# Credit-style pre-charge of the x1 and x2 output-buffer semaphores, with their waits restated, and removal of an unused helper on the scalar engine

A Trainium2 kernel in raw Bass, reviewed for correctness before it was run.

## The reference

~~~python
import numpy as np
import jax
import jax.numpy as jnp
def _softmax(x, axis=-1):
    return jax.nn.softmax(x, axis=axis)
def _gelu(x):
    return jax.nn.gelu(x, approximate=True)
def _silu(x):
    return jax.nn.silu(x)
def _sigmoid(x):
    return jax.nn.sigmoid(x)
def _layernorm(x, axis=-1, eps=1e-05):
    m = jnp.mean(x, axis=axis, keepdims=True)
    v = jnp.var(x, axis=axis, keepdims=True)
    return (x - m) / jnp.sqrt(v + eps)
def _scatter_add(tgt, idx, src, axis=0):
    return tgt.at[idx].add(src)
def _segment_sum(src, seg, n):
    return jax.ops.segment_sum(src, seg, n)
kernel_name = 'mk_flamingo_gated_d1_seqx_r4_f7a218'
def setup_inputs(seed: int=0):
    np.random.seed(seed)
    _w = jnp.asarray
    def _rec_inputs():
        import jax
        import jax.numpy as jnp
        _rk = jax.random.key(seed)
        x = 0.002226 + 0.9996 * jax.random.normal(jax.random.fold_in(_rk, 1), (16, 112, 256), jnp.float32)
        _lenS = 112 - jax.random.randint(jax.random.fold_in(_rk, 7), (16,), 0, max(1, 112 // 4) + 1, jnp.int32)
        _lenS2 = 375 - jax.random.randint(jax.random.fold_in(_rk, 8), (16,), 0, max(1, 375 // 4) + 1, jnp.int32)
        _ctx_1024P = jax.random.normal(jax.random.fold_in(_rk, 11), (16, 16, 256), jnp.float32)
        _ctx_1024c = jax.random.dirichlet(jax.random.fold_in(_rk, 511), 0.3 * jnp.ones((16,), jnp.float32), (16, 375))
        _ctx_1024t = jnp.einsum('bsk,bkd->bsd', _ctx_1024c, _ctx_1024P)
        _ctx_1024t = _ctx_1024t * jax.lax.rsqrt(jnp.mean(jnp.square(_ctx_1024t)) + 1e-12) * 0.953939
        ctx_1024 = -7.10856e-05 + 0.999911 * (_ctx_1024t + 0.3 * jax.random.normal(jax.random.fold_in(_rk, 611), (16, 375, 256), jnp.float32))
        _validS = jnp.arange(112)[None, :] < _lenS[:, None]
        _validS2 = jnp.arange(375)[None, :] < _lenS2[:, None]
        _causal = jnp.tril(jnp.ones((112, 112), dtype=bool))
        mask_BxS2_bk0 = jnp.logical_not(jnp.broadcast_to(_validS2[:, :], (16, 375)))
        _g = jax.random.normal(jax.random.fold_in(_rk, 9001), (2, 1), jnp.float32)
        _g = jnp.sign(_g) * jnp.maximum(jnp.abs(_g), 1.0) + (_g == 0) * 1.0
        g_xattn = _g[0]
        g_ffn = _g[1]
        return (x, ctx_1024, mask_BxS2_bk0, g_xattn, g_ffn)
    x, ctx_1024, mask_BxS2_bk0, g_xattn, g_ffn = _rec_inputs()
    def _L0_xattn_setup():
        import jax, jax.numpy as jnp
        import numpy as np
        DIM, DIM_HEAD, HEADS, SCALE = (256, 64, 8, 8.0)
        INNER = DIM_HEAD * HEADS
        LN_EPS = 1e-05
        L2_EPS = 1e-12
        def layer_norm(x, w, b):
            mu = jnp.mean(x, axis=-1, keepdims=True)
            var = jnp.mean(jnp.square(x - mu), axis=-1, keepdims=True)
            return (x - mu) * jax.lax.rsqrt(var + LN_EPS) * w + b
        def l2norm(t):
            n = jnp.sqrt(jnp.sum(jnp.square(t), axis=-1, keepdims=True))
            return t / jnp.maximum(n, L2_EPS)
        key = jax.random.key(seed)
        ks = jax.random.split(key, 8)
        b, n, m = (8, 2048, 64)
        x = jax.random.normal(ks[0], (b, n, DIM), dtype=jnp.float32)
        latents = jax.random.normal(ks[1], (b, m, DIM), dtype=jnp.float32)
        mask = jax.random.randint(ks[2], (b, n), 0, 2) > 0
        Wq = jax.random.normal(ks[3], (DIM, INNER), dtype=jnp.float32) * DIM ** (-0.5)
        Wkv = jax.random.normal(ks[4], (DIM, 2 * INNER), dtype=jnp.float32) * DIM ** (-0.5)
        Wo = jax.random.normal(ks[5], (INNER, DIM), dtype=jnp.float32) * INNER ** (-0.5)
        return {'x': x, 'latents': latents, 'mask': mask, 'ln_x_w': jnp.ones((DIM,)), 'ln_x_b': jnp.zeros((DIM,)), 'ln_l_w': jnp.ones((DIM,)), 'ln_l_b': jnp.zeros((DIM,)), 'Wq': Wq, 'Wkv': Wkv, 'q_scale': jnp.ones((DIM_HEAD,)), 'k_scale': jnp.ones((DIM_HEAD,)), 'Wo': Wo, 'ln_o_w': jnp.ones((DIM,)), 'ln_o_b': jnp.zeros((DIM,))}
    _L0_xattn_all = _L0_xattn_setup()
    _L0_xattn_in = {k: v for k, v in _L0_xattn_all.items() if k in ('ln_x_w', 'ln_x_b', 'ln_l_w', 'ln_l_b', 'Wq', 'Wkv', 'q_scale', 'k_scale', 'Wo', 'ln_o_w', 'ln_o_b')}
    del _L0_xattn_all
    def _L0_ffn_setup():
        import jax, jax.numpy as jnp
        import numpy as np
        B, L, H, E, FF, C = (4, 512, 256, 8, 1024, 2)
        key = jax.random.key(seed)
        ks = jax.random.split(key, 6)
        s = 0.02
        return {'x': jax.random.normal(ks[0], (B, L, H), dtype=jnp.float32), 'Wg': jax.random.normal(ks[1], (H, E), dtype=jnp.float32) * s, 'W1': jax.random.normal(ks[2], (E, H, FF), dtype=jnp.float32) * s, 'b1': jnp.zeros((E, FF), dtype=jnp.float32), 'W2': jax.random.normal(ks[3], (E, FF, H), dtype=jnp.float32) * s, 'b2': jnp.zeros((E, H), dtype=jnp.float32)}
    _L0_ffn_all = _L0_ffn_setup()
    _L0_ffn_in = {k: v for k, v in _L0_ffn_all.items() if k in ('Wg', 'W1', 'b1', 'W2', 'b2')}
    del _L0_ffn_all
    return {'x': x, 'ctx_1024': ctx_1024, 'mask_BxS2_bk0': mask_BxS2_bk0, 'g_xattn': g_xattn, 'g_ffn': g_ffn, 'L0_xattn_ln_x_w': _L0_xattn_in['ln_x_w'], 'L0_xattn_ln_x_b': _L0_xattn_in['ln_x_b'], 'L0_xattn_ln_l_w': _L0_xattn_in['ln_l_w'], 'L0_xattn_ln_l_b': _L0_xattn_in['ln_l_b'], 'L0_xattn_Wq': _L0_xattn_in['Wq'], 'L0_xattn_Wkv': _L0_xattn_in['Wkv'], 'L0_xattn_q_scale': _L0_xattn_in['q_scale'], 'L0_xattn_k_scale': _L0_xattn_in['k_scale'], 'L0_xattn_Wo': _L0_xattn_in['Wo'], 'L0_xattn_ln_o_w': _L0_xattn_in['ln_o_w'], 'L0_xattn_ln_o_b': _L0_xattn_in['ln_o_b'], 'L0_ffn_Wg': _L0_ffn_in['Wg'], 'L0_ffn_W1': _L0_ffn_in['W1'], 'L0_ffn_b1': _L0_ffn_in['b1'], 'L0_ffn_W2': _L0_ffn_in['W2'], 'L0_ffn_b2': _L0_ffn_in['b2']}
def reference(x, ctx_1024, mask_BxS2_bk0, g_xattn, g_ffn, L0_xattn_ln_x_w, L0_xattn_ln_x_b, L0_xattn_ln_l_w, L0_xattn_ln_l_b, L0_xattn_Wq, L0_xattn_Wkv, L0_xattn_q_scale, L0_xattn_k_scale, L0_xattn_Wo, L0_xattn_ln_o_w, L0_xattn_ln_o_b, L0_ffn_Wg, L0_ffn_W1, L0_ffn_b1, L0_ffn_W2, L0_ffn_b2):
    import jax
    import jax.numpy as jnp
    def _L0_xattn_ref(x, latents, mask, ln_x_w, ln_x_b, ln_l_w, ln_l_b, Wq, Wkv, q_scale, k_scale, Wo, ln_o_w, ln_o_b):
        import jax, jax.numpy as jnp
        import numpy as np
        DIM, DIM_HEAD, HEADS, SCALE = (256, 64, 8, 8.0)
        INNER = DIM_HEAD * HEADS
        LN_EPS = 1e-05
        L2_EPS = 1e-12
        def layer_norm(x, w, b):
            mu = jnp.mean(x, axis=-1, keepdims=True)
            var = jnp.mean(jnp.square(x - mu), axis=-1, keepdims=True)
            return (x - mu) * jax.lax.rsqrt(var + LN_EPS) * w + b
        def l2norm(t):
            n = jnp.sqrt(jnp.sum(jnp.square(t), axis=-1, keepdims=True))
            return t / jnp.maximum(n, L2_EPS)
        b, n, _ = x.shape
        m = latents.shape[1]
        x = layer_norm(x, ln_x_w, ln_x_b)
        latents = layer_norm(latents, ln_l_w, ln_l_b)
        q = latents @ Wq
        kv_input = jnp.concatenate([x, latents], axis=1)
        kv = kv_input @ Wkv
        k, v = jnp.split(kv, 2, axis=-1)
        def to_heads(t):
            return t.reshape(t.shape[0], t.shape[1], HEADS, DIM_HEAD).transpose(0, 2, 1, 3)
        q, k, v = map(to_heads, (q, k, v))
        q = l2norm(q) * q_scale
        k = l2norm(k) * k_scale
        sim = jnp.einsum('bhid,bhjd->bhij', q, k) * SCALE
        full_mask = jnp.concatenate([mask, jnp.ones((b, m), dtype=bool)], axis=1)[:, None, None, :]
        max_neg = -jnp.finfo(sim.dtype).max
        sim = jnp.where(full_mask, sim, max_neg)
        attn = jax.nn.softmax(sim.astype(jnp.float32), axis=-1).astype(sim.dtype)
        out = jnp.einsum('bhij,bhjd->bhid', attn, v)
        out = out.transpose(0, 2, 1, 3).reshape(b, m, INNER)
        return layer_norm(out @ Wo, ln_o_w, ln_o_b)
    def _L0_ffn_ref(x, Wg, W1, b1, W2, b2):
        import jax, jax.numpy as jnp
        import numpy as np
        B, L, H, E, FF, C = (4, 512, 256, 8, 1024, 2)
        b, l, h = x.shape
        e = Wg.shape[1]
        n = b * l
        k = min(max(int(n * C / e), 1), n)
        xt = x.reshape(n, h)
        S = jax.nn.sigmoid(xt @ Wg).T
        G, I = jax.lax.top_k(S, k)
        ex = xt[I]
        hid = jax.nn.gelu(jnp.einsum('ekh,ehf->ekf', ex, W1) + b1[:, None, :], approximate=False)
        out = (jnp.einsum('ekf,efh->ekh', hid, W2) + b2[:, None, :]) * G[..., None]
        new_x = jnp.zeros_like(xt).at[I.reshape(-1)].add(out.reshape(-1, h))
        return new_x.reshape(b, l, h)
    x = x + jnp.tanh(g_xattn[0]) * _L0_xattn_ref(ctx_1024, _layernorm(x, axis=-1), mask_BxS2_bk0, L0_xattn_ln_x_w, L0_xattn_ln_x_b, L0_xattn_ln_l_w, L0_xattn_ln_l_b, L0_xattn_Wq, L0_xattn_Wkv, L0_xattn_q_scale, L0_xattn_k_scale, L0_xattn_Wo, L0_xattn_ln_o_w, L0_xattn_ln_o_b)
    x = x + jnp.tanh(g_ffn[0]) * _L0_ffn_ref(_layernorm(x, axis=-1), L0_ffn_Wg, L0_ffn_W1, L0_ffn_b1, L0_ffn_W2, L0_ffn_b2)
    return x
_drawn_inputs = setup_inputs
def setup_inputs(seed=0):
    import zlib
    import numpy as np
    out = dict(_drawn_inputs(seed))
    spreads = {'L0_xattn_ln_x_w': (1.0, 0.2),
     'L0_xattn_ln_x_b': (0.0, 0.1),
     'L0_xattn_ln_l_w': (1.0, 0.2),
     'L0_xattn_ln_l_b': (0.0, 0.1),
     'L0_xattn_q_scale': (1.0, 0.2),
     'L0_xattn_k_scale': (1.0, 0.2),
     'L0_xattn_ln_o_w': (1.0, 0.2),
     'L0_xattn_ln_o_b': (0.0, 0.1),
     'L0_ffn_b1': (0.0, 0.343),
     'L0_ffn_b2': (0.0, 0.1)}
    factors = {}
    for name, (base, spread) in spreads.items():
        noise = np.random.default_rng([zlib.crc32(name.encode()), seed]).standard_normal(out[name].shape)
        drawn = base * np.exp(spread * noise) if base else spread * noise
        out[name] = jnp.asarray(drawn.astype(out[name].dtype))
    for name, factor in factors.items():
        out[name] = (out[name] * factor).astype(out[name].dtype)
    return out
~~~

## The kernel before

This version passed the check below.

Parts that the change does not touch are left out, as marked.

~~~python
from contextlib import ExitStack
import concourse.bass as bass
from concourse import mybir
ALU = mybir.AluOpType
ACT = mybir.ActivationFunctionType
AX = mybir.AxisListType
F32 = mybir.dt.float32
BF16 = mybir.dt.bfloat16
F16 = mybir.dt.float16
I32 = mybir.dt.int32
U32 = mybir.dt.uint32
U8 = mybir.dt.uint8
P = 128
LN_EPS = 1e-5
L2_EPS = 1e-12
SCALE = 8.0
MASKED = 1e30
MIN_START = 3e38
SIGMOID_ONE = 17.328680
ABOVE = 100000.0
class Slot:
    def __init__(self, half, par, batches, steady=False):
# ... lines 23 to 29 left out
    def at(self, k):
        return self.s + k, (self.par + k) % 2, self.half + (self.par + k) // 2
def flamingo_block_kernel(
    nc, x, ctx_1024, mask, g_xattn, g_ffn, ln_x_w, ln_x_b, ln_l_w, ln_l_b, Wq, Wkv, q_scale, k_scale,
    Wo, ln_o_w, ln_o_b, Wg, W1, b1, W2, b2, out,
):
    B, S, D = x.shape
    M = ctx_1024.shape[1]
    DH = q_scale.shape[0]
    INNER = Wq.shape[1]
    H = INNER // DH
    E, _, FF = W1.shape
    KD = D // P
    KI = INNER // P
    KF = FF // P
    R = 3
    CP = M // R
    KEYS = M + S
    KT = 4
    KR = (KEYS + KT - 1) // KT
    KP = KR * KT
    TOK = B * S
    CAP = TOK * 2 // E
    ST = CAP // S
    assert CP * R == M and ST * S == CAP and B * E == P and KEYS < 512
    tokens = nc.dram_tensor("tokens_scratch", [TOK, D], F32).ap()
    out_rows = out.rearrange("b t d -> (b t) d")
    T_ORDER = ("xT0", "xT1", "x2T", "kT0", "gate", "oT", "kT1", "kT2", "kT3", "qT")
    def t_present(slot):
        return [n for n in T_ORDER if (slot.tail if n == "oT" else slot.gate if n in ("x2T", "gate") else slot.project)]
    FIRST = [Slot(-1, 0, B), Slot(-1, 1, B), Slot(0, 0, B), Slot(0, 1, B)]
    LOOP = (1, B // 2 - 1)
    LAST = [Slot(B // 2 - 1, 0, B), Slot(B // 2 - 1, 1, B), Slot(B // 2, 0, B), Slot(B // 2, 1, B)]
    START2 = sum(len(t_present(s)) for s in FIRST)
    def t_number(slot, name):
# ... lines 65 to 69 left out
        else:
            before = START2 + sum(len(t_present(Slot(s // 2, s % 2, B))) for s in range(2, slot.s))
        return before + names.index(name) + 1
    T_ALL = t_number(LAST[-1], "gate")
    def wait_for(eng, sem, count):
        if isinstance(count, int) and count <= 0:
            return
        eng.wait_ge(sem, count)
    def run_slots(eng, do):
# ... lines 79 to 85 left out
    with ExitStack() as stack:
        def sb(name, shape, dt=F32):
            return stack.enter_context(nc.sbuf_tensor(name, shape, dt))
        def ps(name, shape, dt=F32):
            return stack.enter_context(nc.psum_tensor(name, shape, dt))
        def sem(name):
            return stack.enter_context(nc.semaphore(name))
# ... lines 93 to 136 left out
        V = sb("V", [P, 2, KT, INNER])
# ... lines 138 to 191 left out
        tok_i = sb("tok_i", [S, B * E], I32)
        slots_i = sb("slots_i", [S, CAP], I32)
        slots16 = sb("slots16", [S, CAP], F16)
        onehot = V[0:S, :, :, :].rearrange("s a t n -> s (a t n)").bitcast(BF16)[:, 0:B * CAP].rearrange(
            "s (b c) -> s b c", b=B)
        idx_f = sb("idx_f", [S, ST])
# ... lines 198 to 200 left out
        ex = sb("ex", [S, 2, ST, D])
        exT = sb("exT", [P, KD, CAP])
        w1 = sb("w1", [P, 2, KD, FF])
        w2 = sb("w2", [P, 2, KF, D])
        b1_rows = sb("b1_rows", [E * KF, P])
        b1T = sb("b1T", [P, E * KF])
        b2_all = sb("b2_all", [S, E, D])
        hidT = kT[:, :, :, :].rearrange("p a c k -> p (a c k)")[:, 0:KF * CAP].rearrange("p (f c) -> p f c", f=KF)
        y_b = sb("y_b", [S, ST, D])
        y = sb("y", [S, 2, ST, D])
        bankS = ps("bankS", [P, 2, 512])
        bankP = ps("bankP", [P, 2, 512])
        bankT = ps("bankT", [P, 512])
        bankK = ps("bankK", [P, 512])
# ... lines 215 to 221 left out
        mask_in = sem("mask_in")
        x1_out = [sem("x1_out0"), sem("x1_out1")]
        x2_out = [sem("x2_out0"), sem("x2_out1")]
        w_in = [sem("w_in0"), sem("w_in1")]
        ex_in = [sem("ex_in0"), sem("ex_in1")]
# ... lines 227 to 237 left out
        eps_done, eps2_done = sem("eps_done"), sem("eps2_done")
        zc_mul, zc_done, zl_mul, zl_done = sem("zc_mul"), sem("zc_done"), sem("zl_mul"), sem("zl_done")
        t_full, t_free = sem("t_full"), sem("t_free")
        k_full, k_free = sem("k_full"), sem("k_free")
        sq_done, ss_done, max_done, rn_done = sem("sq_done"), sem("ss_done"), sem("max_done"), sem("rn_done")
        v_full, v_free = sem("v_full"), sem("v_free")
        nm_done = sem("nm_done")
        s_full, neg_done, exp_done = sem("s_full"), sem("neg_done"), sem("exp_done")
        p_full, p_free = sem("p_full"), sem("p_free")
        pv_done = sem("pv_done")
        rden_done, on_done = sem("rden_done"), sem("on_done")
        wo_full, wo_stat, wo_mv, wo_eps, wo_rstd, wo_free = (
            sem(n) for n in ("wo_full", "wo_stat", "wo_mv", "wo_eps", "wo_rstd", "wo_free"))
        yw_done, yb_done, x1_done = sem("yw_done"), sem("yb_done"), sem("x1_done")
        g_stat, g_mv, g_eps, g_rstd, x2_done = (sem(n) for n in ("g_stat", "g_mv", "g_eps", "g_rstd", "x2_done"))
        v_step = sem("v_step")
        score_full = sem("score_full")
        counted, totalled = sem("counted"), sem("totalled")
        eqT_full, eqT_copied, prefix_full = sem("eqT_full"), sem("eqT_copied"), sem("prefix_full")
        chosen_full, chosenT_copied, place_full = sem("chosen_full"), sem("chosenT_copied"), sem("place_full")
        tied_done, eq_done, chosen_done = sem("tied_done"), sem("eq_done"), sem("chosen_done")
        sig_done = sem("sig_done")
        b1_full, b1_done = sem("b1_full"), sem("b1_done")
        hot_done, id_full, idx_done = sem("hot_done"), sem("id_full"), sem("idx_done")
        ext_full, ext_free = sem("ext_full"), sem("ext_free")
        h_full, h_free = sem("h_full"), sem("h_free")
        y_full, y_free, y_done = sem("y_full"), sem("y_free"), sem("y_done")
        v_exp, gate_sum = sem("v_exp"), sem("gate_sum")
        N_SMALL = 15
        block = stack.enter_context(nc.Block())
        @block.sync
        def _(sp):
            def load_raw(slot, k):
                b, par, n = slot.at(k)
                wait_for(sp, z0_done, b - 1)
                wait_for(sp, xn_done, b - 1)
                sp.dma_start(ctx_in[:, par, :, :], ctx_1024[b].rearrange("(p r) d -> p r d", r=R)).then_inc(raw_in[par], 16)
                sp.dma_start(x_in[:, par, :], x[b]).then_inc(raw_in[par], 16)
            def load_res(slot, k):
                b, par, n = slot.at(k)
                wait_for(sp, x1_done, b - 1)
                sp.dma_start(x_res[:, par, :], x[b]).then_inc(res_in[par], 16)
            start = Slot(0, 0, B)
            load_raw(start, 0)
            for n, row in enumerate((ln_x_w, ln_x_b)):
                sp.dma_start(ctx_w[:, n, :], row.partition_broadcast(P)).then_inc(small_in, 16)
            for n, row in enumerate((ln_l_w, ln_l_b)):
                sp.dma_start(lat_w[:, n, :], row.partition_broadcast(P)).then_inc(small_in, 16)
            sp.dma_start(wkv[:, :, :], Wkv.rearrange("(k p) n -> p k n", p=P)).then_inc(wkv_in, 16)
            load_raw(start, 1)
            sp.dma_start(wq[:, :, :], Wq.rearrange("(k p) n -> p k n", p=P)).then_inc(wq_in, 16)
            for n, row in enumerate((ln_o_w, ln_o_b)):
                sp.dma_start(o_w[:, n, :], row.partition_broadcast(P)).then_inc(small_in, 16)
            for n, g in enumerate((g_xattn, g_ffn)):
                sp.dma_start(gains[:, n:n + 1], g.partition_broadcast(P)).then_inc(small_in, 16)
            for n, s_ in enumerate((q_scale, k_scale)):
                for half in range(P // DH):
                    sp.dma_start(qk[half * DH:(half + 1) * DH, n:n + 1], s_.rearrange("(p o) -> p o", o=1)).then_inc(small_in, 16)
            sp.dma_start(mask8[:, :], mask.rearrange("b m -> (b m)").partition_broadcast(S)).then_inc(mask_in, 16)
            sp.dma_start(wo[:, :, :], Wo.rearrange("(k p) n -> p k n", p=P)).then_inc(wo_in, 16)
            sp.dma_start(wg[:, :, :], Wg.rearrange("(k p) n -> p k n", p=P)).then_inc(small_in, 16)
            sp.dma_start(b1_rows[:, :], b1.rearrange("e (k p) -> (e k) p", p=P)).then_inc(small_in, 16)
            sp.dma_start(b2_all[:, :, :], b2.partition_broadcast(S)).then_inc(small_in, 16)
            sp.dma_start(x_res[:, 0, :], x[0]).then_inc(res_in[0], 16)
            def do(slot):
                if slot.gate:
                    b, par, n = slot.at(-2)
                    wait_for(sp, x2_done, b + 1)
                    sp.dma_start(tokens.rearrange("(b t) d -> b t d", t=S)[b], x2[:, par, :]).then_inc(x2_out[par], 16)
                if slot.steady or 2 <= slot.s + 4 < B:
                    load_raw(slot, 4)
                if slot.tail:
                    b, par, n = slot.at(-1)
                    wait_for(sp, x1_done, b + 1)
                    sp.dma_start(out[b], x1[:, par, :]).then_inc(x1_out[par], 16)
                if slot.steady or 1 <= slot.s + 1 < B:
                    load_res(slot, 1)
            for slot in FIRST:
                do(slot)
            with sp.Fori(LOOP[0], LOOP[1] - 1) as half:
                for par in range(2):
                    do(Slot(half, par, B, steady=True))
            for slot in [Slot(B // 2 - 2, 0, B), Slot(B // 2 - 2, 1, B)] + LAST:
                do(slot)
            def load_expert(e, par, n):
                wait_for(sp, y_full, 2 * (e - 1))
                sp.dma_start(w1[:, par, :, :], W1[e].rearrange("(k p) n -> p k n", p=P)).then_inc(w_in[par], 16)
                sp.dma_start(w2[:, par, :, :], W2[e].rearrange("(k p) n -> p k n", p=P)).then_inc(w_in[par], 16)
            load_expert(0, 0, 0)
            load_expert(1, 1, 0)
            with sp.Fori(1, E // 2) as n:
                for par in range(2):
                    load_expert(2 * n + par, par, n)
        @block.gpsimd
        def _(pool):
            nc.gpsimd.iota(diff[:, :], [[1, P]], base=P, channel_multiplier=-1).then_inc(iota_done, 1)
            nc.gpsimd.memset(minus_half[:, :], -0.5)
            nc.gpsimd.memset(var_eps[:, :], 1.0).then_inc(pool_set, 1)
            nc.gpsimd.iota(slots_i[:, :], [[1, CAP]], base=1, channel_multiplier=0)
            nc.gpsimd.iota(ids_i[:, :], [[1, B], [0, E]], base=0, channel_multiplier=0)
            nc.gpsimd.iota(tok_i[:, :], [[0, B * E]], base=0, channel_multiplier=1).then_inc(iota_done, 1)
            pool.wait_ge(pool_set, 1)
            def do(slot):
# ... lines 341 to 365 left out
                    rnorms(1)
                if slot.norm:
                    b, _, _ = slot.at(2)
                    wait_for(pool, small_in, 16 * N_SMALL)
                    wait_for(pool, z0_done, b + 1)
                    if slot.project:
                        wait_for(pool, t_full, t_number(slot, "xT1"))
                    w_row = ctx_w[0:CP, 0:1, :].to_broadcast([CP, R, D])
                    nc.gpsimd.tensor_tensor(z[0:CP, 0:R, :], z0[0:CP, 0:R, :], w_row, ALU.mult).then_inc(zc_mul, 1)
                if slot.project:
                    rnorms(2)
                if slot.norm:
                    b, _, _ = slot.at(2)
                    wait_for(pool, mv2_done, b + 1)
                    settle(pool)
                    nc.gpsimd.tensor_scalar(var_eps2[0:S, :], mean_var2[0:S, 1:2], LN_EPS, None, ALU.add).then_inc(eps2_done, 1)
                    wait_for(pool, eps2_done, b + 1)
                    nc.gpsimd.tensor_tensor(rstd2[0:S, :], var_eps2[0:S, :], minus_half[0:S, 0:1], ALU.pow).then_inc(rstd2_done, 1)
                    wait_for(pool, zc_mul, b + 1)
                    b_row = ctx_w[0:CP, 1:2, :].to_broadcast([CP, R, D])
                    nc.gpsimd.tensor_tensor(z[0:CP, 0:R, :], z[0:CP, 0:R, :], b_row, ALU.add).then_inc(zc_done, 1)
                if slot.project:
                    rnorms(3)
                if slot.norm:
                    b, _, _ = slot.at(2)
                    wait_for(pool, z0x_done, b + 1)
                    nc.gpsimd.tensor_tensor(z[0:S, R, :], z0[0:S, R, :], lat_w[0:S, 0, :], ALU.mult).then_inc(zl_mul, 1)
                    wait_for(pool, zl_mul, b + 1)
                    nc.gpsimd.tensor_tensor(z[0:S, R, :], z[0:S, R, :], lat_w[0:S, 1, :], ALU.add).then_inc(zl_done, 1)
                if slot.tail:
                    b, par, n = slot.at(-1)
                    wait_for(pool, wo_mv, b + 1)
                    settle(pool)
                    nc.gpsimd.tensor_scalar(ve_o[:, :], mv_o[:, 1:2], LN_EPS, None, ALU.add).then_inc(wo_eps, 1)
                    wait_for(pool, wo_eps, b + 1)
                    nc.gpsimd.tensor_tensor(rstd_o[:, :], ve_o[:, :], minus_half[0:S, 0:1], ALU.pow).then_inc(wo_rstd, 1)
                if slot.project:
                    rnorms(4)
                if slot.tail:
                    b, par, n = slot.at(-1)
                    wait_for(pool, wo_free, b + 1)
                    wait_for(pool, const_done, 2)
                    wait_for(pool, x1_out[par], 16 * n)
                    nc.gpsimd.tensor_tensor(x1[:, par, :], y_o[:, :], o_w[0:S, 0, :], ALU.mult).then_inc(yw_done, 1)
                    wait_for(pool, yw_done, b + 1)
                    nc.gpsimd.tensor_tensor(x1[:, par, :], x1[:, par, :], o_w[0:S, 1, :], ALU.add).then_inc(yb_done, 1)
                    wait_for(pool, yb_done, b + 1)
                    wait_for(pool, res_in[par], 16 * (n + 1))
                    nc.gpsimd.tensor_tensor(x1[:, par, :], x1[:, par, :], x_res[:, par, :], ALU.add).then_inc(x1_done, 1)
            run_slots(pool, do)
            def gather(e, par, n):
                wait_for(pool, idx_done, e + 1)
                wait_for(pool, ext_full, 2 * (e - 1))
                settle(pool)
                for t in range(ST):
                    nc.gpsimd.indirect_dma_start(
                        ex[:, par, t, :], None, tokens[:, :],
                        bass.IndirectOffsetOnAxis(ap=idx[:, par, t:t + 1], axis=0),
                        bounds_check=TOK - 1).then_inc(ex_in[par], 16)
            def scatter(e, par, n):
                wait_for(pool, y_done, e + 1)
                if par:
                    wait_for(pool, y_out[0], 16 * ST * (n + 1))
                else:
                    wait_for(pool, y_out[1], 16 * ST * n)
                settle(pool)
                for t in range(ST):
                    nc.gpsimd.indirect_dma_start(
                        out_rows[:, :], bass.IndirectOffsetOnAxis(ap=idx[:, par, t:t + 1], axis=0),
                        y[:, par, t, :], None, bounds_check=TOK - 1,
                        compute_op=ALU.add).then_inc(y_out[par], 16)
            for par in range(2):
                pool.wait_ge(x2_out[par], 16 * (B // 2))
            gather(0, 0, 0)
            for par in range(2):
                pool.wait_ge(x1_out[par], 16 * (B // 2))
            gather(1, 1, 0)
            scatter(0, 0, 0)
            with pool.Fori(1, E // 2) as n:
                gather(2 * n, 0, n)
                scatter(2 * n - 1, 1, n - 1)
                gather(2 * n + 1, 1, n)
                scatter(2 * n, 0, n)
            scatter(E - 1, 1, E // 2 - 1)
            for par in range(2):
                pool.wait_ge(y_out[par], 16 * ST * (E // 2))
        @block.scalar
        def _(act):
            act.wait_ge(small_in, 16 * N_SMALL)
            nc.scalar.activation(tanhs[:, :], gains[:, :], ACT.Tanh).then_inc(tanh_done, 1)
            def empty_t(slot, name, dst, src, **kw):
                wait_for(act, t_full, t_number(slot, name))
                nc.scalar.activation(dst, src, ACT.Copy, **kw).then_inc(t_free, 1)
            def square(slot, m):
                b, _, _ = slot.at(1)
                rows = KR if m < KT else S
                wait_for(act, k_full, 5 * b + m + 1)
                wait_for(act, ss_done, 5 * b + (m - 1 if m else 0))
                nc.scalar.activation(sq[0:rows, m % 2, :], bankK[0:rows, 0:INNER], ACT.Square).then_inc(sq_done, 1)
            def empty_v(slot, t):
                b, par, _ = slot.at(1)
                wait_for(act, v_full, KT * b + t + 1)
                nc.scalar.activation(V[0:KR, par, t, :], bankV[0:KR, 0:INNER], ACT.Copy).then_inc(v_free, 1)
            def empty_k(slot, t):
                b, par, _ = slot.at(1)
                src = bankT[:, 0:KI * KR].rearrange("p (c k) -> p c k", c=KI)
                empty_t(slot, f"kT{t}", kT[:, par, :, t * KR:(t + 1) * KR], src)
            def exp(slot, h):
                b, par, _ = slot.at(0)
                wait_for(act, neg_done, H * b + h + 1)
                wait_for(act, p_full, H * b + h - 1)
                if h == 0:
                    wait_for(act, rden_done, b - 1)
                nc.scalar.activation(prob[:, h % 2, :], negs[:, h % 2, :], ACT.Exp, bias=least[:, h:h + 1],
                                     scale=-1.0, accum_out=den[:, par, h:h + 1]).then_inc(exp_done, 1)
            def empty_p(n, h):
                wait_for(act, p_full, n)
                wait_for(act, pv_done, n - 2)
                nc.scalar.activation(pT[0:KR, h % 2, :, :],
                                     bankP[0:KR, h % 2, 0:KT * S].rearrange("p (t s) -> p t s", t=KT),
                                     ACT.Copy).then_inc(p_free, 1)
            def do(slot):
                for h in range(H):
# ... lines 489 to 502 left out
                            empty_t(slot, "gate", logits[:, bass.ds(b * E, E)], bankT[0:S, 0:E])
                        if slot.project:
                            empty_v(slot, 1)
                        if slot.tail:
                            empty_t(slot, "oT", oT[:, :, :], bankT[:, 0:KI * S].rearrange("p (c s) -> p c s", c=KI))
                    if slot.project:
                        if h == 4:
                            empty_k(slot, 1)
                        if h == 5:
                            square(slot, 3)
                        if h == 6:
                            square(slot, 4)
                        if h == 7:
                            empty_v(slot, 3)
                    b, _, _ = slot.at(0)
                    if h == 0 and slot.tail:
                        empty_p(H * b, H - 1)
                    if h > 0 and slot.heads:
                        empty_p(H * b + h, h - 1)
                    if slot.project:
                        if h == 0:
                            empty_t(slot, "xT1", xT[:, 1, 0:KEYS], bankT[:, 0:KEYS])
                        if h == 1:
                            empty_v(slot, 0)
                        if h == 2:
                            empty_k(slot, 0)
                        if h == 3:
                            square(slot, 2)
                        if h == 4:
                            empty_v(slot, 2)
                        if h == 5:
                            empty_k(slot, 2)
                        if h == 6:
                            empty_k(slot, 3)
                        if h == 7:
                            b, par, _ = slot.at(1)
                            wait_for(act, const_done, 3)
                            empty_t(slot, "qT", qT[:, par, :, :],
                                    bankT[:, 0:KI * S].rearrange("p (c s) -> p c s", c=KI), scale=qk_scale[:, 0:1])
            run_slots(act, do)
            act.wait_ge(t_free, T_ALL)
            nc.scalar.activation(sig[:, :], logits[:, :], ACT.Sigmoid).then_inc(sig_done, 1)
            def expert(e, par, n):
                def empty_ex(e1, kc):
                    wait_for(act, ext_full, 2 * e1 + kc + 1)
                    nc.scalar.activation(exT[:, kc, :], bankP[:, kc, 0:CAP], ACT.Copy).then_inc(ext_free, 1)
                return empty_ex
            def empty_ex(e, kc):
                wait_for(act, ext_full, 2 * e + kc + 1)
                nc.scalar.activation(exT[:, kc, :], bankP[:, kc, 0:CAP], ACT.Copy).then_inc(ext_free, 1)
            def hidden(e):
                for f in range(KF):
                    wait_for(act, h_full, KF * e + f + 1)
                    wait_for(act, y_full, 2 * e)
                    nc.scalar.activation(hidT[:, f, :], bankS[:, f % 2, 0:CAP], ACT.Gelu,
                                         bias=b1T[:, bass.ds(e * KF + f, 1)]).then_inc(h_free, 1)
            act.wait_ge(b1_done, 1)
            for kc in range(KD):
                empty_ex(0, kc)
            hidden(0)
            with act.Fori(1, E) as e:
                for kc in range(KD):
                    empty_ex(e, kc)
                hidden(e)
        @block.vector
        def _(dve):
            dve.wait_ge(iota_done, 1)
            nc.vector.tensor_scalar(ident[:, :], diff[:, :], float(P), None, ALU.is_equal)
            nc.vector.tensor_scalar(same[:, :], diff[:, :], E - 1, None, ALU.bitwise_and).then_inc(v_step, 1)
            nc.vector.memset(nm[:, :, M:KEYS], 0.0)
            nc.vector.memset(nm[:, :, KEYS:KP], MASKED)
            nc.vector.memset(xT[:, :, KEYS:KP], 0.0)
            nc.vector.memset(ones_b[:, :], 1.0)
            nc.vector.tensor_scalar(upto[:, :], diff[:, :], float(P), None, ALU.is_ge)
            nc.vector.tensor_scalar(before_e[:, :], diff[:, :], float(P), None, ALU.is_gt).then_inc(const_done, 1)
            n_steps = [1]
            def link(ins):
                n_steps[0] += 1
                ins.then_inc(v_step, 1)
                dve.wait_ge(v_step, n_steps[0])
            dve.wait_ge(v_step, 1)
            link(nc.vector.tensor_scalar(same_e[:, :], same[:, :], 0.0, None, ALU.is_equal))
            link(nc.vector.tensor_tensor(before_e[:, :], before_e[:, :], same_e[:, :], ALU.mult))
            link(nc.vector.tensor_copy(ident_b[:, :], ident[:, :]))
            dve.wait_ge(iota_done, 2)
            nc.vector.tensor_copy(slots16[:, :], slots_i[:, :])
            nc.vector.tensor_copy(carry[:, :, 0], ids_i[:, :])
            link(nc.vector.tensor_copy(carry[:, :, 1], tok_i[:, :]))
            def norm_begin(slot):
# ... lines 592 to 653 left out
                b, par, _ = slot.at(0)
                if h == 0:
                    wait_for(dve, nm_done, b + 1)
                wait_for(dve, s_full, H * b + h + 1)
                wait_for(dve, exp_done, H * b + h - 1)
                settle(dve)
                nc.vector.tensor_tensor_reduce(negs[:, h % 2, :], bankS[0:S, h % 2, 0:KP], nm[:, par, :], 1.0, MIN_START,
                                               ALU.add, ALU.min, least[:, h:h + 1]).then_inc(neg_done, 1)
            def divide(slot):
                b, par, _ = slot.at(-1)
                wait_for(dve, exp_done, H * (b + 1))
                nc.vector.reciprocal(rden[:, :], den[:, par, :]).then_inc(rden_done, 1)
                wait_for(dve, rden_done, b + 1)
                wait_for(dve, pv_done, H * (b + 1))
                if slot.s is not None and (slot.gate):
                    wait_for(dve, wo_full, b)
                nc.vector.tensor_tensor(on[:, :].rearrange("s (h d) -> s h d", h=H),
                                        bankO[0:S, 0:INNER].rearrange("s (h d) -> s h d", h=H),
                                        rden[:, :].unsqueeze(2).to_broadcast([S, H, DH]), ALU.mult).then_inc(on_done, 1)
            def out_stats(slot):
                b, _, _ = slot.at(-1)
                wait_for(dve, wo_full, b + 1)
                nc.vector.bn_stats(stat_o[:, :], bankV[0:S, 0:D]).then_inc(wo_stat, 1)
                wait_for(dve, wo_stat, b + 1)
                settle(dve)
                nc.vector.bn_aggr(mv_o[:, :], stat_o[:, :]).then_inc(wo_mv, 1)
            def out_norm(slot):
                b, _, _ = slot.at(-1)
                wait_for(dve, wo_rstd, b + 1)
                wait_for(dve, yw_done, b)
                nc.vector.tensor_scalar(y_o[:, :], bankV[0:S, 0:D], mv_o[:, 0:1], rstd_o[:, :],
                                        ALU.subtract, ALU.mult).then_inc(wo_free, 1)
            def gate_stats(slot):
                b, par, _ = slot.at(-2)
                wait_for(dve, x1_done, b + 1)
                nc.vector.bn_stats(stat_g[:, :], x1[:, par, :]).then_inc(g_stat, 1)
                wait_for(dve, g_stat, b + 1)
                settle(dve)
                nc.vector.bn_aggr(mv_g[:, :], stat_g[:, :]).then_inc(g_mv, 1)
            def gate_norm(slot):
                b, par, n = slot.at(-2)
                wait_for(dve, g_rstd, b + 1)
                wait_for(dve, x2_out[par], 16 * n)
                nc.vector.tensor_scalar(x2[:, par, :], x1[:, par, :], mv_g[:, 0:1], rstd_g[:, :],
                                        ALU.subtract, ALU.mult).then_inc(x2_done, 1)
            dve.wait_ge(small_in, 16 * N_SMALL)
            dve.wait_ge(tanh_done, 1)
            nc.vector.tensor_scalar(o_w[:, :, :], o_w[:, :, :], tanhs[:, 0:1], None, ALU.mult).then_inc(const_done, 1)
            nc.vector.tensor_scalar(qk_scale[:, :], qk[:, 0:1], qk[:, 1:2], -SCALE, ALU.mult, ALU.mult).then_inc(const_done, 1)
            def do(slot):
                for h in range(H):
                    if slot.heads:
                        negated(slot, h)
                    if h == 0:
                        if slot.gate:
                            gate_stats(slot)
                        if slot.norm:
                            norm_begin(slot)
                    if h == 1:
                        if slot.gate:
                            gate_norm(slot)
                        if slot.project:
                            sum_squares(slot, 0)
                            unit(slot, 0)
                    if h == 2:
                        if slot.tail:
                            divide(slot)
                        if slot.project:
                            sum_squares(slot, 1)
                            unit(slot, 1)
                    if h == 3 and slot.norm:
                        norm_rows(slot)
                    if h == 4:
                        if slot.project:
                            sum_squares(slot, 2)
                            unit(slot, 2)
                        if slot.norm:
                            norm_again(slot)
                    if h == 5:
                        if slot.project:
                            sum_squares(slot, 3)
                            unit(slot, 3)
                        if slot.norm:
                            norm_end(slot)
                        if slot.project:
# ... lines 739 to 760 left out
            BITS = 16
# ... lines 762 to 768 left out
            def search(values, least_value, base):
# ... lines 770 to 772 left out
                with dve.Fori(0, BITS) as i:
# ... lines 774 to 776 left out
                    dve.wait_ge(totalled, base + i + 1)
                    nc.vector.tensor_scalar(take[:, :], bankO[:, 0:1], float(CAP), step[:, 0:1],
                                            ALU.is_ge, ALU.mult)
                    nc.vector.tensor_scalar(step[:, 0:1], step[:, 0:1], 0.5, None, ALU.mult).then_inc(v_step, 1)
# ... lines 781 to 799 left out
            dve.wait_ge(eqT_full, 1)
            nc.vector.tensor_copy(eqT[:, :], bankP[0:S, 0, 0:P // 2].bitcast(BF16)).then_inc(eqT_copied, 1)
            dve.wait_ge(prefix_full, 1)
            link(nc.vector.tensor_copy(earlier[:, :], bankO[:, 1:2]))
            link(nc.vector.tensor_scalar(need[:, :], bankO[:, 0:1], -1.0, float(CAP), ALU.mult, ALU.add))
            link(nc.vector.tensor_scalar(first_eq[:, :], bankS[:, 0, 0:S], earlier[:, :], need[:, :], ALU.add, ALU.is_le))
            link(nc.vector.tensor_tensor(first_eq[:, :], first_eq[:, :], eq_b[:, :], ALU.mult))
# ... lines 807 to 810 left out
            dve.wait_ge(chosen_full, 1)
            link(nc.vector.tensor_copy(chosenT[:, :], bankP[0:S, 0, 0:P // 2].bitcast(BF16)))
            nc.vector.tensor_copy(first_eq[0:S, 0:1], chosenT[:, 0:1]).then_inc(chosenT_copied, 1)
            dve.wait_ge(place_full, 1)
# ... lines 815 to 876 left out
        def _(pe):
# ... lines 878 to 938 left out
            def t_before(slot):
                return t_number(slot, t_present(slot)[0]) - 1
            def transpose_p(n, h):
                wait_for(pe, exp_done, n)
                wait_for(pe, p_free, n - 2)
                for t in range(KT):
                    last = nc.tensor.transpose(bankP[0:KR, h % 2, t * S:(t + 1) * S], prob[:, h % 2, t * KR:(t + 1) * KR],
                                               ident[0:S, 0:S])
                last.then_inc(p_full, 1)
# ... lines 948 to 1055 left out
            pe.wait_ge(eq_done, 1)
            nc.tensor.transpose(bankP[0:S, 0, 0:P // 2].bitcast(BF16), eq_b[:, :], ident_b[:, :]).then_inc(eqT_full, 1)
            pe.wait_ge(eq_done, 2)
            nc.tensor.matmul(bankO[:, 0:1], same_e[:, :], gt_count[:, :], start=True, stop=True)
# ... lines 1060 to 1062 left out
            pe.wait_ge(chosen_done, 1)
            nc.tensor.transpose(bankP[0:S, 0, 0:P // 2].bitcast(BF16), chosen[:, :], ident_b[:, :]).then_inc(chosen_full, 1)
            pe.wait_ge(chosenT_copied, 1)
            nc.tensor.matmul(bankS[0:S, 0, 0:P], upto[0:S, 0:S], chosenT[:, :], start=True, stop=False)
# ... lines 1067 to 1077 left out
            def transpose_ex(e, par, n):
                wait_for(pe, ex_in[par], 16 * ST * (n + 1))
                wait_for(pe, ext_free, 2 * e)
                for kc in range(KD):
                    for t in range(ST):
                        last = nc.tensor.transpose(bankP[:, kc, t * S:(t + 1) * S], ex[:, par, t, kc * P:(kc + 1) * P],
                                                   ident[0:S, 0:S])
                    last.then_inc(ext_full, 1)
            def expert_in(e, par, n):
                wait_for(pe, w_in[par], 32 * (n + 1))
                wait_for(pe, ext_free, 2 * (e + 1))
                for f in range(KF):
                    wait_for(pe, h_free, KF * e + f - 1)
                    for kc in range(KD):
                        last = nc.tensor.matmul(bankS[:, f % 2, 0:CAP], w1[:, par, kc, f * P:(f + 1) * P], exT[:, kc, :],
                                                start=(kc == 0), stop=(kc == KD - 1))
                    last.then_inc(h_full, 1)
# ... lines 1095 to 1105 left out
            transpose_ex(0, 0, 0)
            def expert(e, par, n, more=True):
                if more:
                    find(e + 1)
# ... lines 1110 to 1113 left out
            for par in range(2):
                expert(par, par, 0)
            with pe.Fori(1, E // 2 - 1) as n:
                for par in range(2):
                    expert(2 * n + par, par, n)
            expert(E - 2, 0, E // 2 - 1)
            expert(E - 1, 1, E // 2 - 1, more=False)
_INS = ['x', 'ctx_1024', 'mask_BxS2_bk0', 'g_xattn', 'g_ffn', 'L0_xattn_ln_x_w', 'L0_xattn_ln_x_b',
        'L0_xattn_ln_l_w', 'L0_xattn_ln_l_b', 'L0_xattn_Wq', 'L0_xattn_Wkv', 'L0_xattn_q_scale',
        'L0_xattn_k_scale', 'L0_xattn_Wo', 'L0_xattn_ln_o_w', 'L0_xattn_ln_o_b', 'L0_ffn_Wg', 'L0_ffn_W1',
        'L0_ffn_b1', 'L0_ffn_W2', 'L0_ffn_b2']
_OUTS = [((16, 112, 256), 'float32')]
def kernel(**inputs):
# ... lines 1127 to 1132 left out
    for name in _INS:
        a = _np.ascontiguousarray(inputs[name])
        arrays[f"in_{name}_dram"] = a
        args.append(nc.dram_tensor(f"in_{name}_dram", a.shape, _mybir.dt.from_np(a.dtype), kind="ExternalInput").ap())
    for i, (shape, dtype) in enumerate(_OUTS):
        dt = _mybir.dt.from_np(_np.dtype(dtype))
        args.append(nc.dram_tensor(f"out_{i}_dram", shape, dt, kind="ExternalOutput").ap())
    flamingo_block_kernel(nc, *args)
    r = _run(nc, [arrays], core_ids=[0])
    got = tuple(r.results[0][f"out_{i}_dram"] for i in range(len(_OUTS)))
    return got[0]
~~~

## The change

The two-deep `x1` and `x2` buffers are handed back by the completion semaphores of their store DMAs. The change gives each of these four semaphores one initial credit of 16 from the sync engine, so that the first use of each buffer takes the same wait as every later one. Each wait on them rises by 16, to `16 * (n + 1)` in the slots and `16 * (B // 2 + 1)` before the gather and the scatter. A dead nested `expert` helper in the scalar block is removed.

~~~diff
--- before.py
+++ after.py
@@ -276,8 +276,11 @@
             def load_res(slot, k):
                 b, par, n = slot.at(k)
                 wait_for(sp, x1_done, b - 1)
                 sp.dma_start(x_res[:, par, :], x[b]).then_inc(res_in[par], 16)
+            for par in range(2):
+                sp.sem_inc(x1_out[par], 16)
+                sp.sem_inc(x2_out[par], 16)
             start = Slot(0, 0, B)
             load_raw(start, 0)
             for n, row in enumerate((ln_x_w, ln_x_b)):
                 sp.dma_start(ctx_w[:, n, :], row.partition_broadcast(P)).then_inc(small_in, 16)
@@ -404,9 +407,9 @@
                 if slot.tail:
                     b, par, n = slot.at(-1)
                     wait_for(pool, wo_free, b + 1)
                     wait_for(pool, const_done, 2)
-                    wait_for(pool, x1_out[par], 16 * n)
+                    wait_for(pool, x1_out[par], 16 * (n + 1))
                     nc.gpsimd.tensor_tensor(x1[:, par, :], y_o[:, :], o_w[0:S, 0, :], ALU.mult).then_inc(yw_done, 1)
                     wait_for(pool, yw_done, b + 1)
                     nc.gpsimd.tensor_tensor(x1[:, par, :], x1[:, par, :], o_w[0:S, 1, :], ALU.add).then_inc(yb_done, 1)
                     wait_for(pool, yb_done, b + 1)
@@ -434,12 +437,12 @@
                         out_rows[:, :], bass.IndirectOffsetOnAxis(ap=idx[:, par, t:t + 1], axis=0),
                         y[:, par, t, :], None, bounds_check=TOK - 1,
                         compute_op=ALU.add).then_inc(y_out[par], 16)
             for par in range(2):
-                pool.wait_ge(x2_out[par], 16 * (B // 2))
+                pool.wait_ge(x2_out[par], 16 * (B // 2 + 1))
             gather(0, 0, 0)
             for par in range(2):
-                pool.wait_ge(x1_out[par], 16 * (B // 2))
+                pool.wait_ge(x1_out[par], 16 * (B // 2 + 1))
             gather(1, 1, 0)
             scatter(0, 0, 0)
             with pool.Fori(1, E // 2) as n:
                 gather(2 * n, 0, n)
@@ -541,13 +544,8 @@
                                     bankT[:, 0:KI * S].rearrange("p (c s) -> p c s", c=KI), scale=qk_scale[:, 0:1])
             run_slots(act, do)
             act.wait_ge(t_free, T_ALL)
             nc.scalar.activation(sig[:, :], logits[:, :], ACT.Sigmoid).then_inc(sig_done, 1)
-            def expert(e, par, n):
-                def empty_ex(e1, kc):
-                    wait_for(act, ext_full, 2 * e1 + kc + 1)
-                    nc.scalar.activation(exT[:, kc, :], bankP[:, kc, 0:CAP], ACT.Copy).then_inc(ext_free, 1)
-                return empty_ex
             def empty_ex(e, kc):
                 wait_for(act, ext_full, 2 * e + kc + 1)
                 nc.scalar.activation(exT[:, kc, :], bankP[:, kc, 0:CAP], ACT.Copy).then_inc(ext_free, 1)
             def hidden(e):
@@ -692,9 +690,9 @@
                 nc.vector.bn_aggr(mv_g[:, :], stat_g[:, :]).then_inc(g_mv, 1)
             def gate_norm(slot):
                 b, par, n = slot.at(-2)
                 wait_for(dve, g_rstd, b + 1)
-                wait_for(dve, x2_out[par], 16 * n)
+                wait_for(dve, x2_out[par], 16 * (n + 1))
                 nc.vector.tensor_scalar(x2[:, par, :], x1[:, par, :], mv_g[:, 0:1], rstd_g[:, :],
                                         ALU.subtract, ALU.mult).then_inc(x2_done, 1)
             dve.wait_ge(small_in, 16 * N_SMALL)
             dve.wait_ge(tanh_done, 1)
~~~

## The check

The check is the build for the chip, then a run in the instruction-level simulator with its race detector on. The run must end, and the outputs must be finite and agree with the reference within bounds. The ways it can end:

A. it passes
B. a data race: two accesses to the same memory (SBUF, PSUM or DRAM) that nothing orders, a PSUM bank conflict among them
C. a semaphore race: a wait that different increments can meet, or an increment or clear that is not ordered with a wait and can change what the wait sees
D. deadlock or hang: instructions wait on each other for ever, whether the build finds the cycle, the simulator stops, or the run times out
E. NaN or inf turns up in an output or on the way
F. wrong values: finite, but they differ from the reference by more than the check allows
G. a read of memory that was never written or still holds another tile's data, or an access out of bounds
H. the build refuses the kernel: no space, an operand or instruction that the hardware rules do not allow, or a check of the builder such as low-precision accumulation
I. the chip stops the program with an error

## The review, before the run

The change touches four semaphores, `x1_out[0..1]` and `x2_out[0..1]`, and no data path. What can break is the arithmetic of the credits, the order between two kinds of increment on one semaphore, and whether the builder accepts the increment.

**Counts.** Here B = 16.
- The slots run s = -2..17: four in `FIRST`, half 1..6 in the loop, four in `LAST`. The sync engine peels half = 6 out of its own loop and covers the same slots.
- Tail stores take b = s - 1 for s = 1..16 and gate stores take b = s - 2 for s = 2..17. Each semaphore therefore gets 8 stores, and ends at 16 + 8·16 = 144.
- The final waits ask for `16 * (B // 2 + 1)` = 144. That is exact: every store must have landed and nothing is waited for beyond it.

**Reuse of x1.** Before writing block b with buffer trip n, the pool waits for `16 * (n + 1)`. That is the credit plus n completed stores, so store n-1 of that buffer has landed.
- The first tail is `Slot(0, 1).at(-1)`, which gives par 0, n 0 and a wait of 16, met by the credit.
- The first loop trip has half 1, par 0, which gives par 1, n = half - 1 = 0 and again 16.
- The last has n = 7 and a wait of 128 = 16 + 7·16. No store is waited for before it can be issued.

**Reuse of x2.** `gate_norm` uses `slot.at(-2)`, so n = half - 1 and the wait is 16·half. At half = 1 this is 16, and at half = 8 it is 128. Both match the old condition plus one credit. The expression has the same form as the existing `16 * (n + 1)` on `res_in`, so the register arithmetic is already in use.

**Can a store's increment stand in for the credit?** A store on `x1_out[par]` is issued only after `wait_for(sp, x1_done, b + 1)`. The `x1_done` increment follows `yw_done` and `yb_done`, which follow the pool's wait on `x1_out`. The first store thus comes after the wait for 16 has passed, and store n comes after the wait for 16·(n+1).

The same chain holds for `x2_out` through `x2_done` and `gate_norm`. At most one store per semaphore is in flight, so partial DMA increments cannot mix. The credit precedes the first store both in sync program order and through the consumer's wait.

**The pool's wait of 144 on x2_out.** The pool is a second waiter on a semaphore that the vector engine also watches. Since 144 is the full total and the increments form a chain, no other subset of them can meet it. The gather from `tokens` and the accumulating scatter into `out_rows` remain ordered after the stores.

**Deadlock.** The four `sem_inc` calls are the first sync instructions in the block and wait on nothing. No cycle is added.

**Other readers of x1 and x2.** The DVE reads of `x1` and the PE reads of `x2` are ordered by semaphores that the change does not touch. All visible waits on the four semaphores were raised. One missed in an omitted region would be 16 short, but the sync block and the gather and scatter code are shown almost whole and hold no other.

**Removed helper.** The scalar block's `expert` only returned a closure and was never called there. The later `empty_ex` and `hidden` are the ones used. The PE block has its own `expert`.

**Numerics, shapes, memory.** No operand, dtype, address or bank changes.

**Least trusted place.** `sp.sem_inc(x1_out[par], 16)` mixes a sequencer increment and DMA completions on one semaphore. The Trainium skill's "DMA: Bandwidth & Descriptors" page advises dedicating a semaphore to DMA and having it at 0 at first DMA use. Here it stands at 16.

A builder check on that rule, or a detector that demands a single source per semaphore, would reject the kernel. By ordering and value the use is sound: the increment is a multiple of 16 and every wait is shifted to match.

Chances: A 77%, B 3%, C 9%, D 3%, E 1%, F 1%, G 1%, H 4%, I 1%.

Forecast: A

## The result

The version passed the check.

## Which parts matter

Each of these was run through the same check:

- the change without its part at lines 280 to 280 (from `start = Slot(0, 0, B)`) of the kernel before: deadlocked ("DeadlockException: Deadlock detected! / simulate(): machine quiescent with 8 timeline(s) still parked — deadlock: /   core 0 I-1086: parked on SemWait { wait: SyncWait { sync_type: semaphore, id: 151, ant_name: Some("neg_done"), wait_mode: sem_ge_reg, wait_value: None, wait_reg: Some("Activation_tmp_1083") }, receive_overhead_ns: 4 }")
- the change without its part at lines 408 to 408 (from `wait_for(pool, x1_out[par], 16 * n)`) of the kernel before: failed with a data race ("RaceCondition: Single-core race (core 0) / WRITE(x1) without proper synchronization with prior op READ(x1) that updates x1_out0 to 32, but this WRITE only waited on x1_out0 >= 0. The prior op is SDMA packets on HWDGE queue of SP (qSPDynamicHW) engines 0,1,2,3,4,5,6,7,8,9,10,11,12,13,14,15 (#33 on engine 0). / Prior Instruction I-98 :  SP DMACopy wait:S[x1_done]>=1 out=[dt.float32@out_0_dram_set:[[256, 112], [1, 256]]] in=[dt.float32@x1_set:[[512, 112], [1, 256]]] queue=qSPDynamicHW mode=Copy oob_is_err=True cce_op=AluOpType.bypass single_packet=False ant")
- the change without its part at lines 438 to 441 (from `pool.wait_ge(x2_out[par], 16 * (B // 2))`) of the kernel before: failed with a data race ("RaceCondition: Single-core race (core 0) / READ(tokens_scratch) without proper synchronization with prior op WRITE(tokens_scratch) that updates x2_out0 to 144, but this READ only waited on x2_out0 >= 128. Both are SDMA packets (numbered per (queue, engine) ring, over the whole run, in the order their producers registered them): prior is packets on HWDGE queue of SP (qSPDynamicHW) engines 0,1,2,3,4,5,6,7,8,9,10,11,12,13,14,15 (#96 on engine 0); current is packet #3 on SWDGE queue 0 (qPoolDynamic) engine 11: different DMA queues, and nothing but a waited s")

## Why

The change adds 16 to each of four semaphores and raises every printed wait on them by 16. It holds because three things agree: the credit, the waits inside the slots, and the waits before the gather and scatter. The runs with a part left out tested the credit, the slot wait on `x1_out`, and the pair of waits before the gather and scatter; the slot wait on `x2_out` was not tested alone.

**The credit.** `sp.sem_inc(x1_out[par], 16)` and its `x2_out` twin come first in the sync block and wait on nothing.
- In code order on the pool, the write of block 0 waits `wait_for(pool, x1_out[par], 16 * (n + 1))`, which is 16, before it writes `x1` and raises `x1_done`.
- In code order on sync, the first store into `out` comes after `wait_for(sp, x1_done, b + 1)`, which is 1.
- Without the credit the pool waits for the store and the store waits for the pool. The run without it deadlocked.
- The message names only Activation, parked on `neg_done`. That fits a stall further down: `gate_stats` also waits on `x1_done`, and `exp` waits on the vector engine. The printed text does not list the other parked engines.

**The reuse wait on x1.** Block 2 takes buffer 0 again with n = 1 and now waits for 32, which is the credit plus the store of block 0. With the old `16 * n` it would wait for 16, which the credit alone meets, so the pool could overwrite `x1` while the store still reads it. The run without this part failed on that pair: the store "updates x1_out0 to 32". The tool gives the waited value as 0, where the code's count gives 16. The printed message does not explain the difference, and both are short of 32.

**The waits before gather and scatter.** Each semaphore ends at 16 + 8 · 16 = 144, which is `16 * (B // 2 + 1)`. The old 128 lets the gather start with the last store on that buffer outstanding. The run without this part reported a race on `tokens_scratch`, with "updates x2_out0 to 144" against ">= 128". That part holds the `x1_out` wait too. The message names only `x2_out0`, so the `x1_out` half has no failure of its own shown.

**The wait in `gate_norm`.** It has the same form and the same count. With the old `16 * n`, block 2 would write `x2` after waiting for 16, which the credit meets. A race of the same kind is likely in a later slot. Not run.

**Mixed increments.** A store cannot stand in for the credit. Store n is issued only after `x1_done` or `x2_done`, and those increments follow the consumer's wait for `16 * (n + 1)`. So each semaphore has at most one store in flight, and partial DMA increments cannot mix.

**Other readers.** `gate_stats` and `gate_norm` read `x1` of block b in slot b + 2. The pool rewrites that buffer in slot b + 3, after `wait_for(pool, wo_free, b + 1)` for block b + 2. That `wo_free` increment comes from the vector engine's `out_norm` in slot b + 3, later in its own order.

The removed scalar `expert` was never called in the scalar code printed. No run isolates it.

## On a chip

The Trainium skill's "DMA: Bandwidth & Descriptors" page says to dedicate a semaphore to DMA and that it must be 0 at first DMA use, whereas these four stand at 16, so the kernel departs from that rule. The build and the simulator accepted that; no run on a chip is shown, though the values and order in the code leave none of the printed waits ambiguous.

## The review in hindsight

The forecast was right. The deciding step was the total: "ends at 16 + 8·16 = 144", together with "At most one store per semaphore is in flight". The first is confirmed for `x2_out0` by the tool's own figure of 144. The second closed the semaphore-race suspicion by following `x1_done` and `x2_done` back to the consumer's wait.

The review's "Least trusted place" was sensibly chosen, and the pass shows that neither the builder nor the detector rejects a sequencer increment beside DMA completions here.

One step was thinner than the rest. "The DVE reads of `x1` and the PE reads of `x2` are ordered by semaphores that the change does not touch" quoted no line. For `x1`, `wait_for(pool, wo_free, b + 1)` would have supported it. The conclusion was not affected.

## What to carry to other kernels

When a semaphore is given a starting credit, raise every wait on it by the same amount, the final drain waits included. The runs show both slips: here a missing credit deadlocked the kernel, and a wait left at its old value is met one store early and lets memory be touched while its DMA is in flight. On a semaphore that DMAs increment, a credit also breaks the rule, given under On a chip, that it be 0 at first DMA use; the kernel before, with waits of `16 * n` and no credit, did not need one. Compare each final wait with the full total of credit plus all increments, and check that no later increment can be issued before the wait the credit is meant to serve has passed.
